# A change to a kernel

A Trainium2 kernel in Tile for eight cores. Each change is traced through the code before it is run; then its result is given, and at the end why.

## The kernel

This version passes the check below.

~~~python
import numpy as np
import ml_dtypes
from concourse import mybir
BF = mybir.dt.bfloat16
F32 = mybir.dt.float32
AF = mybir.ActivationFunctionType
ALU = mybir.AluOpType
AX = mybir.AxisListType
ET = mybir.EngineType
NB, T, D = 2, 37, 128
NT = NB * T
NH, NKV = 8, 4
E = 256
R8 = ("core_a", "core_b", "hbm")
def input_shard_spec():
    return {
        "x": (R8, None, None, None),
        "L0_ffn_routed_up": (R8, None, None),
        "L0_ffn_routed_down": (R8, None, None),
    }
def _constants():
    c = np.zeros((128, 4 * NT), np.float32)
    inv = 1.0 / 10000.0 ** (np.arange(0, D, 2, dtype=np.float32) / D)
    pos = np.tile(np.arange(T, dtype=np.float32), NB)
    ang = np.outer(np.concatenate([inv, inv]), pos)
    quarter = float(D) ** -0.25
    c[:, 0:NT] = np.cos(ang) * quarter
    sign = np.where(np.arange(D) < D // 2, -1.0, 1.0)[:, None]
    c[:, NT:2 * NT] = np.sin(ang) * sign * quarter
    t = np.arange(NT)
    ok = (t[:, None] // T == t[None, :] // T) & (t[None, :] <= t[:, None])
    c[:NT, 2 * NT:3 * NT] = np.where(ok, 0.0, -1e30)
    s = t % T
    sel = np.zeros((128, NT), np.float32)
    sel[s, t] = 1.0
    sel[T, s == 0] = 1.0
    sel[T + 1, s > 0] = 1.0
    c[:, 3 * NT:] = sel
    return c.astype(ml_dtypes.bfloat16)
def kernel(tc, ins, outs):
    nc = tc.nc
    consts = nc.inline_tensor(_constants(), name="vit_consts")
    x = ins["x"]
    out_rows = outs[0][:, :, :].rearrange("(r b) s f -> (b s) r f", r=8)
    with tc.sbuf_pool(name="w", bufs=1) as wp, tc.sbuf_pool(name="a", bufs=1) as ap, \
            tc.psum_pool(name="hp", bufs=1) as hpool, tc.psum_pool(name="tp", bufs=2) as tpool, \
            tc.psum_pool(name="ps", bufs=4) as pp:
        ident_t = ap.tile([128, 128], BF, name="ident")
        nc.gpsimd.memset(ident_t[:], 1.0)
        nc.gpsimd.affine_select(ident_t[:], ident_t[:], pattern=[[-1, 128]], compare_op=ALU.is_equal, fill=0.0, base=0, channel_multiplier=1)
        ident = ident_t[:]
        Wz = ap.tile([128, 256], BF, name="Wz")
        nc.vector.memset(Wz[:], 0.0)
        R = wp.tile([128, E], BF, name="R")
        nc.vector.memset(R[:], 0.0)
        RW = wp.tile([128, E], BF, name="RW")
        nc.vector.memset(RW[:], 0.0)
        epsb = ap.tile([NT, 1], F32, name="epsb")
        nc.vector.memset(epsb[:], 1e-5)
        ones = ap.tile([NT, 128], BF, name="ones")
        nc.vector.memset(ones[:], 1.0)
        XT = ap.tile([128, 2, 3, NT], BF, name="XT")
        nc.vector.memset(XT[:], 0.0)
        Xr = ap.tile([128, 2, 6, 8, 16], BF, name="Xr")
        nc.vector.memset(Xr[:], 0.0)
        X = wp.tile([36, 1536], BF, name="X")
        nc.sync.dma_start(out=X[:], in_=x[:, :, :, :].rearrange("b c (hp p) w -> (b c hp) (p w)", hp=6))
        W = [wp.tile([128, 2, 256], BF, name=f"W{c}") for c in range(3)]
        Wd = ins["L0_tok_W"][:, :].rearrange("(a p) d -> p a d", p=128)
        for c in range(3):
            (nc.scalar, nc.sync)[c % 2].dma_start(out=W[c][:], in_=Wd[:, :, c * 256:(c + 1) * 256])
        nc.gpsimd.dma_start(out=R[0:T, :], in_=ins["L0_tok_pos_embedding"][0, :, :])
        nc.gpsimd.dma_start(out=R[T:T + 1, :], in_=ins["L0_tok_cls_token"][0, :, :])
        nc.gpsimd.dma_start(out=R[T + 1:T + 2, :], in_=ins["L0_tok_b"][:].rearrange("(o e) -> o e", o=1))
        C = wp.tile([128, 4 * NT], BF, name="C")
        nc.sync.dma_start(out=C[:], in_=consts[:, :])
        Wk = wp.tile([128, 2, 512], BF, name="Wk")
        nc.sync.dma_start(out=Wk[:], in_=ins["L0_attn_Wk"][:, :].rearrange("(a p) d -> p a d", p=128))
        Wq = [wp.tile([128, 2, 512], BF, name=f"Wq{i}") for i in range(2)]
        Wqd = ins["L0_attn_Wq"][:, :].rearrange("(a p) d -> p a d", p=128)
        nc.sync.dma_start(out=Wq[0][:], in_=Wqd[:, :, 0:512])
        oU = wp.tile([128, 2, 256], BF, name="oU")
        nc.sync.dma_start(out=oU[:], in_=ins["L0_ffn_routed_up"][:, :, :].rearrange("r e h -> e r h"))
        nc.sync.dma_start(out=Wq[1][:], in_=Wqd[:, :, 512:1024])
        oD = wp.tile([128, 2, 256], BF, name="oD")
        nc.sync.dma_start(out=oD[:], in_=ins["L0_ffn_routed_down"][:, :, :].rearrange("r (p two) e -> p r (two e)", two=2))
        Wv = wp.tile([128, 2, 512], BF, name="Wv")
        nc.sync.dma_start(out=Wv[:], in_=ins["L0_attn_Wv"][:, :].rearrange("(a p) d -> p a d", p=128))
        nc.gpsimd.dma_start(out=RW[0:16, :], in_=ins["L0_ffn_router_w"][:, :])
        sU = wp.tile([128, 2, 256], BF, name="sU")
        nc.sync.dma_start(out=sU[:], in_=ins["L0_ffn_shared_up"][:, :, :].rearrange("r e h -> e r h"))
        sD = wp.tile([128, 2, 256], BF, name="sD")
        nc.sync.dma_start(out=sD[:], in_=ins["L0_ffn_shared_down"][:, :, :].rearrange("r (p two) e -> p r (two e)", two=2))
        Wo = wp.tile([128, 8, 256], BF, name="Wo")
        nc.sync.dma_start(out=Wo[:], in_=ins["L0_attn_Wo"][:, :].rearrange("(a p) d -> p a d", p=128))
        cs = C[:, 0:2 * NT].rearrange("p (k t) -> p k t", k=2).unsqueeze(2).to_broadcast([128, 2, 3, NT])
        mask = C[0:NT, 2 * NT:3 * NT].unsqueeze(1).to_broadcast([NT, 4, NT])
        sel = C[:, 3 * NT:4 * NT]
        UT = ap.tile([128, 8, 2, 2, 128], BF, name="UT")
        DT = ap.tile([128, 8, 2, 2, 128], BF, name="DT")
        every = ap.tile([NT, 8, E], BF, name="every")
        cc_scope = tc.collective(replica_groups=[list(range(8))], shared_outs=[UT[:], DT[:], every[:]], sems=3)
        cc = cc_scope.__enter__()
        semU, semD, semG = cc.sems
        sched = tc.manual_schedule(engines={ET.PE, ET.DVE, ET.Activation})
        sched.__enter__()
        nc.scalar.preload_act_table_set("natural_log_exp_and_others")
        H = hpool.tile([NT, E], F32, name="H")
        scratch = hpool.tile([128, 256], F32, name="scratch")
        def warm(n, cols=256):
            for _ in range(n):
                nc.tensor.matmul(scratch[:, 0:cols], lhsT=Wz[:, 0:128], rhs=Wz[:, 0:cols], start=True, stop=True)
        warm(10)
        Xv = X[:].rearrange("q (hf p w c) -> q hf p w c", hf=2, p=8, w=6)
        for hf in range(2):
            nc.vector.tensor_copy(Xr[0:36, hf].rearrange("q w p c -> q p w c"), Xv[:, hf])
        WT = ap.tile([128, 6, 256], BF, name="WT")
        def w_transposes(c):
            pw = tpool.tile([128, 2, 256], BF, name="pw", tag="tp")
            for hf in range(2):
                for eh in range(2):
                    nc.tensor.transpose(pw[:, hf, eh * 128:(eh + 1) * 128], W[c][:, eh, hf * 128:(hf + 1) * 128], ident)
            return pw
        pX = pp.tile([128, 2, 3, 2, 6, 6], BF, name="pX", tag="ps")
        def x_transposes(hf):
            for w in range(6):
                nc.tensor.transpose(pX[:, hf, :, :, w, :].rearrange("p c b h -> p b c h"), Xr[:, hf, w].rearrange("q p c -> q (p c)"), ident[:, 0:36])
        def x_evac(hf):
            nc.vector.tensor_copy(
                XT[:, hf].rearrange("p c (b t) -> p (c b) t", b=2)[:, :, 1:T].rearrange("p g (h w) -> p g h w", w=6),
                pX[:, hf].rearrange("p c b w h -> p (c b) h w"))
        def embed(k, first=False, last=False):
            nc.tensor.matmul(H[:], lhsT=XT[:, k % 2, k // 2, :], rhs=WT[:, k, :], start=first, stop=last, skip_group_check=True)
        x_transposes(0)
        pw0 = w_transposes(0)
        nc.scalar.copy(WT[:, 0:2, :], pw0[:])
        x_transposes(1)
        x_evac(0)
        pw1 = w_transposes(1)
        x_evac(1)
        nc.scalar.copy(WT[:, 2:4, :], pw1[:])
        pw2 = w_transposes(2)
        nc.vector.tensor_copy(WT[:, 4:6, :], pw2[:])
        embed(0, first=True)
        embed(1)
        embed(2)
        embed(3)
        nc.tensor.matmul(H[:], lhsT=sel, rhs=R[:], start=False, stop=False, skip_group_check=True)
        embed(4)
        embed(5, last=True)
        def layernorm(n, during_rstd, during_center):
            st = ap.tile([NT, 6], F32, name=f"st{n}")
            nc.vector.bn_stats(st[:], H[:])
            mv = ap.tile([NT, 2], F32, name=f"mv{n}")
            nc.vector.bn_aggr(mv[:], st[:])
            lv = ap.tile([NT, 1], F32, name=f"lv{n}")
            nc.scalar.activation(lv[:], mv[:, 1:2], AF.Ln, bias=epsb[:])
            rs = ap.tile([NT, 1], F32, name=f"rs{n}")
            nc.scalar.activation(rs[:], lv[:], AF.Exp, scale=-0.5)
            hc = ap.tile([NT, E], BF, name=f"hc{n}")
            nc.vector.tensor_scalar_sub(hc[:], H[:], mv[:, 0:1])
            during_rstd()
            dg = ap.tile([NT, NT], BF, name=f"dg{n}")
            nc.vector.tensor_scalar_mul(dg[:], ident[0:NT, 0:NT], rs[:])
            during_center()
            pt = pp.tile([128, 2, NT], F32, name=f"pt{n}", tag="ps")
            for c in range(2):
                nc.tensor.matmul(pt[:, c, :], lhsT=hc[:, c * 128:(c + 1) * 128], rhs=dg[:], start=True, stop=True)
            xT = ap.tile([128, 2, NT], BF, name=f"xT{n}")
            nc.scalar.copy(xT[:], pt[:])
            return xT
        def t_expert(src):
            pw = tpool.tile([128, 2, 2, 128], BF, name="pw", tag="tp")
            for r in range(2):
                for c in range(2):
                    nc.tensor.transpose(pw[:, r, c, :], src[:, r, c * 128:(c + 1) * 128], ident)
            return pw
        def rot(i, src):
            t = ap.tile([128, 2, 4, 2, 64], BF, name=f"rot{i}")
            v = src[:].rearrange("p a (h two d) -> p (a h) two d", two=2, d=64)
            tv = t[:].rearrange("p a h two d -> p (a h) two d")
            for s in range(2):
                nc.vector.tensor_copy(tv[:, :, s, :], v[:, :, 1 - s, :])
            return t[:].rearrange("p a h two d -> p a h (two d)")
        rots = []
        UTm = ap.tile([128, 2, 2, 128], BF, name="UTm")
        DTm = ap.tile([128, 2, 2, 128], BF, name="DTm")
        def ln1_fill():
            rots.append(rot(0, Wk))
        def ln1_fill2():
            rots.append(rot(1, Wq[0]))
            warm(3)
            pwU = t_expert(oU)
            nc.scalar.copy(UTm[:], pwU[:])
            warm(3)
        xT = layernorm(1, ln1_fill, ln1_fill2)
        rk, rq = rots[0], [rots[1], rot(2, Wq[1])]
        cc.remote_dma_broadcast_einops(UT[:].rearrange("p R a b c -> p R (a b c)"), UTm[:].rearrange("p a b c -> p (a b c)"), remote_sem=semU, repeat="R p f -> S p R f")
        ORDER = [(0, 1, 4), (5, 6, 7), (2, 3, 8), (9, 10, 11)]
        def head_w(hh):
            if hh < 4:
                return Wk[:].rearrange("p a (h d) -> p a h d", h=4)[:, :, hh], rk[:, :, hh]
            q, j = divmod(hh - 4, 4)
            return Wq[q][:].rearrange("p a (h d) -> p a h d", h=4)[:, :, j], rq[q][:, :, j]
        def qk(g):
            ps = pp.tile([128, 2, 3, NT], F32, name="pqk", tag="ps")
            for j, hh in enumerate(ORDER[g]):
                for r, wt in enumerate(head_w(hh)):
                    for c in range(2):
                        nc.tensor.matmul(ps[:, r, j, :], lhsT=wt[:, c, :], rhs=xT[:, c, :], start=c == 0, stop=c == 1)
            return ps
        def rope(g, ps):
            ab = ap.tile([128, 2, 3, NT], BF, name=f"ab{g}")
            nc.vector.tensor_tensor(ab[:], ps[:], cs, op=ALU.mult)
            return ab
        def kadd(g, ab):
            K = ap.tile([128, 2, NT], BF, name=f"K{g}")
            nc.gpsimd.tensor_tensor(K[:], ab[:, 0, 0:2], ab[:, 1, 0:2], op=ALU.add)
            return K
        def scores(g, abk, abq, K):
            S = pp.tile([NT, 4, NT], F32, name="S", tag="ps")
            nc.tensor.matmul(S[:], lhsT=ident[0:NT, 0:NT], rhs=mask, start=True, stop=False, skip_group_check=True)
            for j in range(4):
                a = abk[:, :, 2] if j == 0 else abq[:, :, j - 1]
                for r in range(2):
                    nc.tensor.matmul(S[:, j, :], lhsT=a[:, r], rhs=K[:, j // 2, :], start=False, stop=r == 1, skip_group_check=True)
            return S
        def softmax_max(g, S):
            nmx = ap.tile([NT, 4], F32, name=f"nmx{g}")
            nc.vector.tensor_reduce(nmx[:], S[:], axis=AX.X, op=ALU.max, negate=True)
            return nmx
        def softmax_exp(g, S, nmx):
            P = ap.tile([NT, 4, NT], BF, name=f"P{g}")
            for j in range(4):
                nc.scalar.activation(P[:, j], S[:, j], AF.Exp, bias=nmx[:, j:j + 1])
            return P
        def p_transpose(g, P):
            pP = pp.tile([NT, 4, NT], BF, name="pP", tag="ps")
            for j in range(4):
                nc.tensor.transpose(pP[:, j, :], P[:, j, :], ident[0:NT, 0:NT])
            PT = ap.tile([NT, 4, NT], BF, name=f"PT{g}")
            nc.vector.tensor_copy(PT[:], pP[:])
            return PT
        OT = ap.tile([128, NH, NT], BF, name="OT")
        def attend(g, PT):
            pR = pp.tile([128, 4, NT], F32, name="pR", tag="ps")
            nc.tensor.matmul(pR[:], lhsT=ones[:], rhs=PT[:], start=True, stop=True)
            pO = pp.tile([128, 4, NT], F32, name="pO", tag="ps")
            for j in range(2):
                kv = g * 2 + j
                nc.tensor.matmul(pO[:, 2 * j:2 * j + 2, :], lhsT=V[:, kv * 128:(kv + 1) * 128], rhs=PT[:, 2 * j:2 * j + 2, :], start=True, stop=True)
            return pR, pO
        def normalize(g, pR, pO):
            rc = ap.tile([128, 4, NT], F32, name=f"rc{g}")
            nc.vector.reciprocal(rc[:], pR[:])
            nc.vector.tensor_tensor(OT[:, g * 4:g * 4 + 4, :], pO[:], rc[:], op=ALU.mult)
        pA = qk(0)
        abA = rope(0, pA)
        KA = kadd(0, abA)
        pB = qk(1)
        abB = rope(1, pB)
        pwD = t_expert(oD)
        nc.scalar.copy(DTm[:], pwD[:])
        pC = qk(2)
        abC = rope(2, pC)
        KC = kadd(1, abC)
        cc.remote_dma_broadcast_einops(DT[:].rearrange("p R a b c -> p R (a b c)"), DTm[:].rearrange("p a b c -> p (a b c)"), remote_sem=semD, repeat="R p f -> S p R f")
        pv = pp.tile([NT, 512], F32, name="pv", tag="ps")
        for c in range(2):
            nc.tensor.matmul(pv[:], lhsT=xT[:, c, :], rhs=Wv[:, c, :], start=c == 0, stop=c == 1)
        V = ap.tile([NT, 512], BF, name="V")
        nc.scalar.copy(V[:], pv[:])
        S0 = scores(0, abA, abB, KA)
        nm0 = softmax_max(0, S0)
        pD = qk(3)
        abD = rope(3, pD)
        P0 = softmax_exp(0, S0, nm0)
        pwS = t_expert(sU)
        sUT = ap.tile([128, 2, 2, 128], BF, name="sUT")
        S1 = scores(1, abC, abD, KC)
        PT0 = p_transpose(0, P0)
        nm1 = softmax_max(1, S1)
        pR0, pO0 = attend(0, PT0)
        P1 = softmax_exp(1, S1, nm1)
        normalize(0, pR0, pO0)
        nc.scalar.copy(sUT[:], pwS[:])
        warm(2)
        pwS2 = t_expert(sD)
        for h in range(4):
            nc.tensor.matmul(H[:], lhsT=OT[:, h, :], rhs=Wo[:, h, :], start=False, stop=False, skip_group_check=True)
        PT1 = p_transpose(1, P1)
        sDT = ap.tile([128, 2, 2, 128], BF, name="sDT")
        nc.scalar.copy(sDT[:], pwS2[:])
        pr = tpool.tile([128, 2, 16], BF, name="pr", tag="tp")
        for c in range(2):
            nc.tensor.transpose(pr[:, c, :], RW[:, c * 128:(c + 1) * 128], ident[:, 0:16])
        RT = ap.tile([128, 2, 16], BF, name="RT")
        nc.scalar.copy(RT[:], pr[:])
        pR1, pO1 = attend(1, PT1)
        normalize(1, pR1, pO1)
        warm(5)
        for h in range(4, 8):
            nc.tensor.matmul(H[:], lhsT=OT[:, h, :], rhs=Wo[:, h, :], start=False, stop=h == NH - 1, skip_group_check=True)
        x2 = layernorm(2, lambda: None, lambda: warm(14))
        cc.wait_inc(semU, 16, acquire=[UT[:]])
        cc.wait_inc(semD, 16, acquire=[DT[:]])
        pl = pp.tile([NT, 16], F32, name="pl", tag="ps")
        for c in range(2):
            nc.tensor.matmul(pl[:], lhsT=x2[:, c, :], rhs=RT[:, c, :], start=c == 0, stop=c == 1)
        def up_w(e):
            return sUT[:, e - 16] if e >= 16 else UT[:, e // 2, e % 2]
        def down_w(e):
            return sDT[:, e - 16] if e >= 16 else DT[:, e // 2, e % 2]
        pu = []
        def up(g):
            p = pp.tile([128, 6, NT], F32, name="pu", tag="ps")
            for j in range(6):
                for c in range(2):
                    nc.tensor.matmul(p[:, j, :], lhsT=up_w(g * 6 + j)[:, c, :], rhs=x2[:, c, :], start=c == 0, stop=c == 1)
            pu.append(p)
        nm = ap.tile([NT, 1], F32, name="nm")
        nc.vector.tensor_reduce(nm[:], pl[:], axis=AX.X, op=ALU.max, negate=True)
        ex = ap.tile([NT, 16], F32, name="ex")
        nc.scalar.activation(ex[:], pl[:], AF.Exp, bias=nm[:])
        nc.scalar.preload_act_table(AF.Gelu)
        L = ap.tile([NT, 16], F32, name="L")
        nc.vector.tensor_copy(L[:], pl[:])
        m8 = ap.tile([NT, 8], F32, name="m8")
        nc.vector.max(m8[:], L[:])
        up(0)
        up(1)
        se = ap.tile([NT, 1], F32, name="se")
        nc.vector.reduce_sum(se[:], ex[:], axis=AX.X)
        g1 = ap.tile([NT, 16], F32, name="g1")
        nc.vector.scalar_tensor_tensor(g1[:], L[:], m8[:, 3:4], ex[:], op0=ALU.is_ge, op1=ALU.mult)
        rse = ap.tile([NT, 1], F32, name="rse")
        nc.vector.reciprocal(rse[:], se[:])
        gt = ap.tile([NT, 16], BF, name="gt")
        nc.vector.tensor_scalar_mul(gt[:], g1[:], rse[:])
        pg = [tpool.tile([128, 12, NT], BF, name="pga", tag="tp"), tpool.tile([128, 4, NT], BF, name="pgb", tag="tp")]
        def gate_ap(e):
            return pg[0][:, e] if e < 12 else pg[1][:, e - 12]
        for e in range(16):
            nc.tensor.transpose(gate_ap(e), gt[:, e:e + 1].to_broadcast([NT, 128]), ident[0:NT, 0:NT])
        up(2)
        Hp = H[:].rearrange("t (p two) -> t two p", two=2)
        act = [ap.tile([128, 6, NT], BF, name=f"act{g}") for g in range(3)]
        ag = [ap.tile([128, 6, NT], BF, name=f"ag{g}") for g in range(3)]
        def gelu(g, lo=0, hi=6):
            nc.scalar.activation(act[g][:, lo:hi], pu[g][:, lo:hi], AF.Gelu)
        def gate_mul(g):
            n = 4 if g == 2 else 6
            src = pg[1][:] if g == 2 else pg[0][:, g * 6:g * 6 + 6]
            nc.vector.tensor_tensor(ag[g][:, 0:n], src, act[g][:, 0:n], op=ALU.mult)
        def down(e, last=False):
            g, j = divmod(e, 6)
            lhs = act[g] if e >= 16 else ag[g]
            nc.tensor.matmul(Hp, lhsT=lhs[:, j, :], rhs=down_w(e), start=False, stop=last, skip_group_check=True)
        warm(6)
        gelu(0)
        gate_mul(0)
        gelu(1)
        for e in range(6):
            down(e)
        gate_mul(1)
        gelu(2, 0, 4)
        gelu(2, 4, 6)
        gate_mul(2)
        for e in range(6, 12):
            down(e)
        for e in (12, 13, 14, 15, 16):
            down(e)
        down(17, last=True)
        mine = ap.tile([NT, E], BF, name="mine")
        nc.scalar.copy(mine[:, 0:128], H[:, 0:128])
        nc.vector.tensor_copy(mine[:, 128:256], H[:, 128:256])
        sched.__exit__(None, None, None)
        cc.remote_dma_broadcast_einops(every[:], mine[:], remote_sem=semG, repeat="R p f -> S p R f")
        cc.wait_inc(semG, 16, acquire=[every[:]])
        cc_scope.__exit__(None, None, None)
        nc.sync.dma_start(out=out_rows, in_=every[:])
~~~

## The check

Each version is built for the chip and then run in the instruction-level simulator with its race detector on. The run must end, and the outputs must be finite and agree with the reference within bounds. A version can fail by a data race, a semaphore race, a deadlock, NaN or inf, wrong values, a read of memory that it has not written, or a refusal by the build. The simulator fills memory that was never written with NaN and refuses most reads of bytes that still belong to an earlier tile. Tile gives a tile its slot at its first write; tiles of one tag take their slots in the order in which the code first writes them, while other ready work may be reordered; a deadlock over slots is found when the kernel is built.

## Change 1, to the kernel above

~~~diff
--- before.py
+++ after.py
@@ -45,6 +45,7 @@
     with tc.sbuf_pool(name="w", bufs=1) as wp, tc.sbuf_pool(name="a", bufs=1) as ap, \
             tc.psum_pool(name="hp", bufs=1) as hpool, tc.psum_pool(name="tp", bufs=2) as tpool, \
             tc.psum_pool(name="ps", bufs=4) as pp:
+        nc.scalar.preload_act_table_set("natural_log_exp_and_others")
         ident_t = ap.tile([128, 128], BF, name="ident")
         nc.gpsimd.memset(ident_t[:], 1.0)
         nc.gpsimd.affine_select(ident_t[:], ident_t[:], pattern=[[-1, 128]], compare_op=ALU.is_equal, fill=0.0, base=0, channel_multiplier=1)
@@ -53,46 +54,44 @@
         nc.vector.memset(Wz[:], 0.0)
         R = wp.tile([128, E], BF, name="R")
         nc.vector.memset(R[:], 0.0)
+        Xr = ap.tile([128, 2, 6, 8, 16], BF, name="Xr")
+        nc.vector.memset(Xr[:], 0.0)
+        XT = ap.tile([128, 2, 3, NT], BF, name="XT")
+        nc.vector.memset(XT[:], 0.0)
         RW = wp.tile([128, E], BF, name="RW")
-        nc.vector.memset(RW[:], 0.0)
+        nc.gpsimd.memset(RW[:], 0.0)
         epsb = ap.tile([NT, 1], F32, name="epsb")
         nc.vector.memset(epsb[:], 1e-5)
-        ones = ap.tile([NT, 128], BF, name="ones")
-        nc.vector.memset(ones[:], 1.0)
-        XT = ap.tile([128, 2, 3, NT], BF, name="XT")
-        nc.vector.memset(XT[:], 0.0)
-        Xr = ap.tile([128, 2, 6, 8, 16], BF, name="Xr")
-        nc.vector.memset(Xr[:], 0.0)
         X = wp.tile([36, 1536], BF, name="X")
         nc.sync.dma_start(out=X[:], in_=x[:, :, :, :].rearrange("b c (hp p) w -> (b c hp) (p w)", hp=6))
         W = [wp.tile([128, 2, 256], BF, name=f"W{c}") for c in range(3)]
         Wd = ins["L0_tok_W"][:, :].rearrange("(a p) d -> p a d", p=128)
         for c in range(3):
             (nc.scalar, nc.sync)[c % 2].dma_start(out=W[c][:], in_=Wd[:, :, c * 256:(c + 1) * 256])
-        nc.gpsimd.dma_start(out=R[0:T, :], in_=ins["L0_tok_pos_embedding"][0, :, :])
-        nc.gpsimd.dma_start(out=R[T:T + 1, :], in_=ins["L0_tok_cls_token"][0, :, :])
-        nc.gpsimd.dma_start(out=R[T + 1:T + 2, :], in_=ins["L0_tok_b"][:].rearrange("(o e) -> o e", o=1))
         C = wp.tile([128, 4 * NT], BF, name="C")
-        nc.sync.dma_start(out=C[:], in_=consts[:, :])
+        nc.sync.dma_start(out=R[0:T, :], in_=ins["L0_tok_pos_embedding"][0, :, :])
+        nc.scalar.dma_start(out=R[T:T + 1, :], in_=ins["L0_tok_cls_token"][0, :, :])
+        nc.sync.dma_start(out=R[T + 1:T + 2, :], in_=ins["L0_tok_b"][:].rearrange("(o e) -> o e", o=1))
+        nc.scalar.dma_start(out=C[:], in_=consts[:, :])
         Wk = wp.tile([128, 2, 512], BF, name="Wk")
         nc.sync.dma_start(out=Wk[:], in_=ins["L0_attn_Wk"][:, :].rearrange("(a p) d -> p a d", p=128))
+        oU = wp.tile([128, 2, 256], BF, name="oU")
+        nc.sync.dma_start(out=oU[:], in_=ins["L0_ffn_routed_up"][:, :, :].rearrange("r e h -> e r h"))
         Wq = [wp.tile([128, 2, 512], BF, name=f"Wq{i}") for i in range(2)]
         Wqd = ins["L0_attn_Wq"][:, :].rearrange("(a p) d -> p a d", p=128)
         nc.sync.dma_start(out=Wq[0][:], in_=Wqd[:, :, 0:512])
-        oU = wp.tile([128, 2, 256], BF, name="oU")
-        nc.sync.dma_start(out=oU[:], in_=ins["L0_ffn_routed_up"][:, :, :].rearrange("r e h -> e r h"))
         nc.sync.dma_start(out=Wq[1][:], in_=Wqd[:, :, 512:1024])
         oD = wp.tile([128, 2, 256], BF, name="oD")
         nc.sync.dma_start(out=oD[:], in_=ins["L0_ffn_routed_down"][:, :, :].rearrange("r (p two) e -> p r (two e)", two=2))
         Wv = wp.tile([128, 2, 512], BF, name="Wv")
         nc.sync.dma_start(out=Wv[:], in_=ins["L0_attn_Wv"][:, :].rearrange("(a p) d -> p a d", p=128))
-        nc.gpsimd.dma_start(out=RW[0:16, :], in_=ins["L0_ffn_router_w"][:, :])
+        Wo = wp.tile([128, 8, 256], BF, name="Wo")
+        nc.sync.dma_start(out=Wo[:], in_=ins["L0_attn_Wo"][:, :].rearrange("(a p) d -> p a d", p=128))
+        nc.sync.dma_start(out=RW[0:16, :], in_=ins["L0_ffn_router_w"][:, :])
         sU = wp.tile([128, 2, 256], BF, name="sU")
         nc.sync.dma_start(out=sU[:], in_=ins["L0_ffn_shared_up"][:, :, :].rearrange("r e h -> e r h"))
         sD = wp.tile([128, 2, 256], BF, name="sD")
         nc.sync.dma_start(out=sD[:], in_=ins["L0_ffn_shared_down"][:, :, :].rearrange("r (p two) e -> p r (two e)", two=2))
-        Wo = wp.tile([128, 8, 256], BF, name="Wo")
-        nc.sync.dma_start(out=Wo[:], in_=ins["L0_attn_Wo"][:, :].rearrange("(a p) d -> p a d", p=128))
         cs = C[:, 0:2 * NT].rearrange("p (k t) -> p k t", k=2).unsqueeze(2).to_broadcast([128, 2, 3, NT])
         mask = C[0:NT, 2 * NT:3 * NT].unsqueeze(1).to_broadcast([NT, 4, NT])
         sel = C[:, 3 * NT:4 * NT]
@@ -104,7 +103,6 @@
         semU, semD, semG = cc.sems
         sched = tc.manual_schedule(engines={ET.PE, ET.DVE, ET.Activation})
         sched.__enter__()
-        nc.scalar.preload_act_table_set("natural_log_exp_and_others")
         H = hpool.tile([NT, E], F32, name="H")
         scratch = hpool.tile([128, 256], F32, name="scratch")
         def warm(n, cols=256):
@@ -136,13 +134,14 @@
         nc.scalar.copy(WT[:, 0:2, :], pw0[:])
         x_transposes(1)
         x_evac(0)
+        x_evac(1)
         pw1 = w_transposes(1)
-        x_evac(1)
-        nc.scalar.copy(WT[:, 2:4, :], pw1[:])
-        pw2 = w_transposes(2)
-        nc.vector.tensor_copy(WT[:, 4:6, :], pw2[:])
+        nc.vector.tensor_copy(WT[:, 2:4, :], pw1[:])
         embed(0, first=True)
         embed(1)
+        pw2 = w_transposes(2)
+        nc.scalar.copy(WT[:, 4, :], pw2[:, 0])
+        nc.vector.tensor_copy(WT[:, 5, :], pw2[:, 1])
         embed(2)
         embed(3)
         nc.tensor.matmul(H[:], lhsT=sel, rhs=R[:], start=False, stop=False, skip_group_check=True)
@@ -175,26 +174,26 @@
                 for c in range(2):
                     nc.tensor.transpose(pw[:, r, c, :], src[:, r, c * 128:(c + 1) * 128], ident)
             return pw
-        def rot(i, src):
+        def rot(i, src, eng):
             t = ap.tile([128, 2, 4, 2, 64], BF, name=f"rot{i}")
             v = src[:].rearrange("p a (h two d) -> p (a h) two d", two=2, d=64)
             tv = t[:].rearrange("p a h two d -> p (a h) two d")
             for s in range(2):
-                nc.vector.tensor_copy(tv[:, :, s, :], v[:, :, 1 - s, :])
+                eng.tensor_copy(tv[:, :, s, :], v[:, :, 1 - s, :])
             return t[:].rearrange("p a h two d -> p a h (two d)")
         rots = []
         UTm = ap.tile([128, 2, 2, 128], BF, name="UTm")
         DTm = ap.tile([128, 2, 2, 128], BF, name="DTm")
-        def ln1_fill():
-            rots.append(rot(0, Wk))
-        def ln1_fill2():
-            rots.append(rot(1, Wq[0]))
-            warm(3)
-            pwU = t_expert(oU)
+        rk = rot(0, Wk, nc.gpsimd)
+        rq = [None, None]
+        warm(4)
+        pwU = t_expert(oU)
+        def ln1_center():
+            rq[0] = rot(1, Wq[0], nc.vector)
             nc.scalar.copy(UTm[:], pwU[:])
-            warm(3)
-        xT = layernorm(1, ln1_fill, ln1_fill2)
-        rk, rq = rots[0], [rots[1], rot(2, Wq[1])]
+            warm(8)
+        xT = layernorm(1, lambda: None, ln1_center)
+        rq[1] = rot(2, Wq[1], nc.vector)
         cc.remote_dma_broadcast_einops(UT[:].rearrange("p R a b c -> p R (a b c)"), UTm[:].rearrange("p a b c -> p (a b c)"), remote_sem=semU, repeat="R p f -> S p R f")
         ORDER = [(0, 1, 4), (5, 6, 7), (2, 3, 8), (9, 10, 11)]
         def head_w(hh):
@@ -213,6 +212,10 @@
             ab = ap.tile([128, 2, 3, NT], BF, name=f"ab{g}")
             nc.vector.tensor_tensor(ab[:], ps[:], cs, op=ALU.mult)
             return ab
+        def drain(g, ps):
+            raw = ap.tile([128, 2, 3, NT], BF, name=f"raw{g}")
+            nc.scalar.copy(raw[:], ps[:])
+            return raw
         def kadd(g, ab):
             K = ap.tile([128, 2, NT], BF, name=f"K{g}")
             nc.gpsimd.tensor_tensor(K[:], ab[:, 0, 0:2], ab[:, 1, 0:2], op=ALU.add)
@@ -234,26 +237,34 @@
             for j in range(4):
                 nc.scalar.activation(P[:, j], S[:, j], AF.Exp, bias=nmx[:, j:j + 1])
             return P
+        def softmax_inverse(g, P):
+            sm = ap.tile([NT, 4], F32, name=f"sm{g}")
+            for j in range(2):
+                nc.vector.reduce_sum(sm[:, 2 * j:2 * j + 2], P[:, 2 * j:2 * j + 2], axis=AX.X)
+            ri = ap.tile([NT, 4], BF, name=f"ri{g}")
+            with nc.allow_low_precision("softmax weights are rounded to bf16"):
+                nc.vector.reciprocal(ri[:], sm[:])
+            return ri
         def p_transpose(g, P):
             pP = pp.tile([NT, 4, NT], BF, name="pP", tag="ps")
             for j in range(4):
                 nc.tensor.transpose(pP[:, j, :], P[:, j, :], ident[0:NT, 0:NT])
-            PT = ap.tile([NT, 4, NT], BF, name=f"PT{g}")
-            nc.vector.tensor_copy(PT[:], pP[:])
-            return PT
+            return pP
         OT = ap.tile([128, NH, NT], BF, name="OT")
         def attend(g, PT):
-            pR = pp.tile([128, 4, NT], F32, name="pR", tag="ps")
-            nc.tensor.matmul(pR[:], lhsT=ones[:], rhs=PT[:], start=True, stop=True)
             pO = pp.tile([128, 4, NT], F32, name="pO", tag="ps")
             for j in range(2):
                 kv = g * 2 + j
                 nc.tensor.matmul(pO[:, 2 * j:2 * j + 2, :], lhsT=V[:, kv * 128:(kv + 1) * 128], rhs=PT[:, 2 * j:2 * j + 2, :], start=True, stop=True)
-            return pR, pO
-        def normalize(g, pR, pO):
-            rc = ap.tile([128, 4, NT], F32, name=f"rc{g}")
-            nc.vector.reciprocal(rc[:], pR[:])
-            nc.vector.tensor_tensor(OT[:, g * 4:g * 4 + 4, :], pO[:], rc[:], op=ALU.mult)
+            return pO
+        def spread(g, ri):
+            pR = tpool.tile([128, 4, NT], BF, name="pR", tag="tp")
+            for j in range(4):
+                nc.tensor.transpose(pR[:, j, :], ri[:, j:j + 1].to_broadcast([NT, 128]), ident[0:NT, 0:NT])
+            return pR
+        def project(g):
+            for h in range(4 * g, 4 * g + 4):
+                nc.tensor.matmul(H[:], lhsT=OT[:, h, :], rhs=Wo[:, h, :], start=False, stop=h == NH - 1, skip_group_check=True)
         pA = qk(0)
         abA = rope(0, pA)
         KA = kadd(0, abA)
@@ -262,9 +273,12 @@
         pwD = t_expert(oD)
         nc.scalar.copy(DTm[:], pwD[:])
         pC = qk(2)
-        abC = rope(2, pC)
+        rawC = drain(2, pC)
+        abC = rope(2, rawC)
         KC = kadd(1, abC)
         cc.remote_dma_broadcast_einops(DT[:].rearrange("p R a b c -> p R (a b c)"), DTm[:].rearrange("p a b c -> p (a b c)"), remote_sem=semD, repeat="R p f -> S p R f")
+        pD = qk(3)
+        rawD = drain(3, pD)
         pv = pp.tile([NT, 512], F32, name="pv", tag="ps")
         for c in range(2):
             nc.tensor.matmul(pv[:], lhsT=xT[:, c, :], rhs=Wv[:, c, :], start=c == 0, stop=c == 1)
@@ -272,41 +286,53 @@
         nc.scalar.copy(V[:], pv[:])
         S0 = scores(0, abA, abB, KA)
         nm0 = softmax_max(0, S0)
-        pD = qk(3)
-        abD = rope(3, pD)
+        abD = rope(3, rawD)
         P0 = softmax_exp(0, S0, nm0)
+        S1 = scores(1, abC, abD, KC)
+        warm(2)
+        nm1 = softmax_max(1, S1)
+        ri0 = softmax_inverse(0, P0)
+        pP0 = p_transpose(0, P0)
+        PT0 = ap.tile([NT, 4, NT], BF, name="PT0")
+        nc.vector.tensor_copy(PT0[:], pP0[:])
+        pO0 = attend(0, PT0)
+        pR0 = spread(0, ri0)
+        P1 = softmax_exp(1, S1, nm1)
+        Rb0 = ap.tile([128, 4, NT], BF, name="Rb0")
+        nc.vector.tensor_copy(Rb0[:], pR0[:])
+        nc.vector.tensor_tensor(OT[:, 0:4, :], pO0[:], Rb0[:], op=ALU.mult)
+        warm(2)
+        pP1 = p_transpose(1, P1)
+        PT1 = ap.tile([NT, 4, NT], BF, name="PT1")
+        nc.scalar.copy(PT1[:], pP1[:])
+        ri1 = softmax_inverse(1, P1)
+        project(0)
+        pO1 = attend(1, PT1)
+        pR1 = spread(1, ri1)
+        Rb1 = ap.tile([128, 4, NT], BF, name="Rb1")
+        nc.scalar.copy(Rb1[:], pR1[:])
+        nc.vector.tensor_tensor(OT[:, 4:8, :], pO1[:], Rb1[:], op=ALU.mult)
         pwS = t_expert(sU)
         sUT = ap.tile([128, 2, 2, 128], BF, name="sUT")
-        S1 = scores(1, abC, abD, KC)
-        PT0 = p_transpose(0, P0)
-        nm1 = softmax_max(1, S1)
-        pR0, pO0 = attend(0, PT0)
-        P1 = softmax_exp(1, S1, nm1)
-        normalize(0, pR0, pO0)
         nc.scalar.copy(sUT[:], pwS[:])
-        warm(2)
-        pwS2 = t_expert(sD)
-        for h in range(4):
-            nc.tensor.matmul(H[:], lhsT=OT[:, h, :], rhs=Wo[:, h, :], start=False, stop=False, skip_group_check=True)
-        PT1 = p_transpose(1, P1)
+        project(1)
         sDT = ap.tile([128, 2, 2, 128], BF, name="sDT")
-        nc.scalar.copy(sDT[:], pwS2[:])
-        pr = tpool.tile([128, 2, 16], BF, name="pr", tag="tp")
-        for c in range(2):
-            nc.tensor.transpose(pr[:, c, :], RW[:, c * 128:(c + 1) * 128], ident[:, 0:16])
         RT = ap.tile([128, 2, 16], BF, name="RT")
-        nc.scalar.copy(RT[:], pr[:])
-        pR1, pO1 = attend(1, PT1)
-        normalize(1, pR1, pO1)
-        warm(5)
-        for h in range(4, 8):
-            nc.tensor.matmul(H[:], lhsT=OT[:, h, :], rhs=Wo[:, h, :], start=False, stop=h == NH - 1, skip_group_check=True)
-        x2 = layernorm(2, lambda: None, lambda: warm(14))
+        def ln2_center():
+            pwS2 = t_expert(sD)
+            pr = tpool.tile([128, 2, 16], BF, name="pr", tag="tp")
+            for c in range(2):
+                nc.tensor.transpose(pr[:, c, :], RW[:, c * 128:(c + 1) * 128], ident[:, 0:16])
+            nc.scalar.copy(RT[:], pr[:])
+            nc.scalar.copy(sDT[:], pwS2[:])
+            warm(9)
+        x2 = layernorm(2, lambda: None, ln2_center)
         cc.wait_inc(semU, 16, acquire=[UT[:]])
         cc.wait_inc(semD, 16, acquire=[DT[:]])
         pl = pp.tile([NT, 16], F32, name="pl", tag="ps")
         for c in range(2):
             nc.tensor.matmul(pl[:], lhsT=x2[:, c, :], rhs=RT[:, c, :], start=c == 0, stop=c == 1)
+        SLOTS = [(16, 17, 0, 1, 2, 3), (4, 5, 6, 7, 8, 9), (10, 11, 12, 13, 14, 15)]
         def up_w(e):
             return sUT[:, e - 16] if e >= 16 else UT[:, e // 2, e % 2]
         def down_w(e):
@@ -314,63 +340,60 @@
         pu = []
         def up(g):
             p = pp.tile([128, 6, NT], F32, name="pu", tag="ps")
-            for j in range(6):
+            for j, e in enumerate(SLOTS[g]):
                 for c in range(2):
-                    nc.tensor.matmul(p[:, j, :], lhsT=up_w(g * 6 + j)[:, c, :], rhs=x2[:, c, :], start=c == 0, stop=c == 1)
+                    nc.tensor.matmul(p[:, j, :], lhsT=up_w(e)[:, c, :], rhs=x2[:, c, :], start=c == 0, stop=c == 1)
             pu.append(p)
         nm = ap.tile([NT, 1], F32, name="nm")
         nc.vector.tensor_reduce(nm[:], pl[:], axis=AX.X, op=ALU.max, negate=True)
         ex = ap.tile([NT, 16], F32, name="ex")
-        nc.scalar.activation(ex[:], pl[:], AF.Exp, bias=nm[:])
+        se = ap.tile([NT, 1], F32, name="se")
+        nc.scalar.activation(ex[:], pl[:], AF.Exp, bias=nm[:], accum_out=se[:])
         nc.scalar.preload_act_table(AF.Gelu)
-        L = ap.tile([NT, 16], F32, name="L")
-        nc.vector.tensor_copy(L[:], pl[:])
         m8 = ap.tile([NT, 8], F32, name="m8")
-        nc.vector.max(m8[:], L[:])
+        nc.vector.max(m8[:], pl[:])
         up(0)
         up(1)
-        se = ap.tile([NT, 1], F32, name="se")
-        nc.vector.reduce_sum(se[:], ex[:], axis=AX.X)
         g1 = ap.tile([NT, 16], F32, name="g1")
-        nc.vector.scalar_tensor_tensor(g1[:], L[:], m8[:, 3:4], ex[:], op0=ALU.is_ge, op1=ALU.mult)
+        nc.vector.scalar_tensor_tensor(g1[:], pl[:], m8[:, 3:4], ex[:], op0=ALU.is_ge, op1=ALU.mult)
         rse = ap.tile([NT, 1], F32, name="rse")
         nc.vector.reciprocal(rse[:], se[:])
         gt = ap.tile([NT, 16], BF, name="gt")
         nc.vector.tensor_scalar_mul(gt[:], g1[:], rse[:])
-        pg = [tpool.tile([128, 12, NT], BF, name="pga", tag="tp"), tpool.tile([128, 4, NT], BF, name="pgb", tag="tp")]
-        def gate_ap(e):
-            return pg[0][:, e] if e < 12 else pg[1][:, e - 12]
-        for e in range(16):
-            nc.tensor.transpose(gate_ap(e), gt[:, e:e + 1].to_broadcast([NT, 128]), ident[0:NT, 0:NT])
-        up(2)
+        pg = [tpool.tile([128, 10, NT], BF, name="pga", tag="tp"), tpool.tile([128, 6, NT], BF, name="pgb", tag="tp")]
+        def gate(lo, hi):
+            for e in range(lo, hi):
+                dst = pg[0][:, e] if e < 10 else pg[1][:, e - 10]
+                nc.tensor.transpose(dst, gt[:, e:e + 1].to_broadcast([NT, 128]), ident[0:NT, 0:NT])
         Hp = H[:].rearrange("t (p two) -> t two p", two=2)
         act = [ap.tile([128, 6, NT], BF, name=f"act{g}") for g in range(3)]
         ag = [ap.tile([128, 6, NT], BF, name=f"ag{g}") for g in range(3)]
         def gelu(g, lo=0, hi=6):
             nc.scalar.activation(act[g][:, lo:hi], pu[g][:, lo:hi], AF.Gelu)
         def gate_mul(g):
-            n = 4 if g == 2 else 6
-            src = pg[1][:] if g == 2 else pg[0][:, g * 6:g * 6 + 6]
-            nc.vector.tensor_tensor(ag[g][:, 0:n], src, act[g][:, 0:n], op=ALU.mult)
-        def down(e, last=False):
-            g, j = divmod(e, 6)
-            lhs = act[g] if e >= 16 else ag[g]
-            nc.tensor.matmul(Hp, lhsT=lhs[:, j, :], rhs=down_w(e), start=False, stop=last, skip_group_check=True)
-        warm(6)
-        gelu(0)
+            src = (pg[0][:, 0:4], pg[0][:, 4:10], pg[1][:])[g]
+            lo = 2 if g == 0 else 0
+            nc.vector.tensor_tensor(ag[g][:, lo:6], src, act[g][:, lo:6], op=ALU.mult)
+        def down(g, lo=0, hi=6, last=False):
+            for j in range(lo, hi):
+                e = SLOTS[g][j]
+                lhs = act[g] if e >= 16 else ag[g]
+                nc.tensor.matmul(Hp, lhsT=lhs[:, j, :], rhs=down_w(e), start=False, stop=last and j == 5, skip_group_check=True)
+        warm(2)
+        up(2)
+        gate(0, 10)
+        gelu(0, 0, 2)
+        gelu(0, 2, 6)
         gate_mul(0)
         gelu(1)
-        for e in range(6):
-            down(e)
         gate_mul(1)
-        gelu(2, 0, 4)
-        gelu(2, 4, 6)
+        down(0, 0, 2)
+        gate(10, 16)
+        gelu(2)
         gate_mul(2)
-        for e in range(6, 12):
-            down(e)
-        for e in (12, 13, 14, 15, 16):
-            down(e)
-        down(17, last=True)
+        down(0, 2, 6)
+        down(1)
+        down(2, last=True)
         mine = ap.tile([NT, E], BF, name="mine")
         nc.scalar.copy(mine[:, 0:128], H[:, 0:128])
         nc.vector.tensor_copy(mine[:, 128:256], H[:, 128:256])
~~~

### Trace

1. Hunks in order.
 - The `natural_log_exp_and_others` preload moves ahead of `manual_schedule`.
 - Memsets are reordered, `RW` is zeroed on gpsimd, and `ones` is removed.
 - The loads of `R`, `RW` and `C` move to the sync and scalar queues; `oU` and `Wo` are loaded earlier.
 - Embed: `pw1` is evacuated by vector; `pw2` is split between scalar and vector, after `embed(1)`.
 - `rot` takes an engine, and `rk` is made on gpsimd; `pwU` (tag `tp`) moves before `layernorm(1)`.
 - New: `drain`, `softmax_inverse`, `spread` (`pR` in `tp`, bf16) and `project`. The `ones` matmul goes.
 - The attention tail is reordered; `pwS2` and `pr` move into `ln2_center`.
 - Experts use `SLOTS`; `accum_out=se[:]` replaces a reduce; `L` goes; `pg` is split 10 + 6.

2. Preload and removed names. All ACT functions before Gelu are Copy, Ln and Exp. The Trainium skill's activation page says one set holds exp and ln, and copy is in every set. The Gelu preload still follows the last Exp. `ones` was read only by the removed matmul in `attend`; `L` has no remaining reader; `rots` is empty and unread. Closed.

3. Loads. `R` is cleared by vector, then rows 0..36, 37 and 38 are written by three disjoint DMAs. `RW` is cleared by gpsimd, then rows 0..15 are written. Tile orders each DMA after the memset it overlaps. Could leaving the gpsimd queue be illegal? The Trainium skill's DMA page says only SWDGE may cast. The tiles are BF; `x`, `L0_attn_Wk`, `L0_tok_W` and others already go by sync into BF tiles, so those inputs are bf16. The dtypes of `L0_tok_pos_embedding`, `L0_tok_cls_token`, `L0_tok_b` and `L0_ffn_router_w` are not printed. Their former queue is also explained by loads that wait on a memset. Nothing printed gives them another dtype; a small residue stays open.

4. Embed. PE order is X half 0, `pw0`, X half 1, `pw1`, `embed(0)`, `embed(1)`, `pw2`, `embed(2)`, and so on. `embed(0)` reads `WT[:,0]` and `XT[:,0,0]`; `embed(1)` reads `XT[:,1]`, filled by `x_evac(1)`. `embed(2)` and `embed(3)` read `WT[:,2:4]` from the vector copy. `embed(4)` and `embed(5)` read indices 4 and 5, written by scalar and vector. Can the two reads of `pw2` collide in one bank? Tile serializes same-bank accesses of two engines within a tile. Do the `pw2` transposes between `embed(1)` and `embed(2)` clear H's written-bits? H is in its own `hp` bank, so no.

5. `rot(0, Wk, nc.gpsimd)` is SBUF to SBUF, bf16, over 128 x 8 x 64, legal for gpsimd. `head_w` reads `rk` and `rq`; `rq[0]` is assigned inside `layernorm(1)` and `rq[1]` before `qk(0)`. KA and KC stay on gpsimd and read vector outputs. Could a collective wait there block `rk`? Printed order puts `rk` well before both broadcasts and waits, and the UT broadcast depends on `pwU`, which needs no `rk`. Closed.

6. Slots of `tp` (2). `pw0` 0, `pw1` 1, `pw2` 0, `pwU` 1, `pwD` 0, `pR0` 1, `pR1` 0, `pwS` 1, `pwS2` 0, `pr` 1, `pga` 0, `pgb` 1. Releases in turn: `WT[:,0:2]` copy; the vector copy of `pw1`; both `pw2` copies; UTm; DTm; `Rb0`; `Rb1`; sUT; sDT; RT. Each release is earlier in its engine's order and needs only PE work earlier than the waiting write. `pgb` is first written by `gate(10, 16)`, after `pga`, and RT was copied long before.

7. Slots of `ps` (4). `pX` 0, `pt1` 1, `pA` 2, `pB` 3, `pC` 0, `pD` 1, `pv` 2, `S0` 3, `S1` 0, `pP0` 1, `pO0` 2, `pP1` 3, `pO1` 0, `pt2` 1, `pl` 2, then three `pu` in 3, 0, 1. `pD` waits on the xT copy, `pv` on rope 0, `S0` on rope 1, `S1` on `rawC`, `pP0` on `rawD`, `pO0` on the V copy, `pP1` on P0, `pO1` on P1, `pt2` on PT0, `pl` on the OT multiply, and the `pu` on PT1, the second OT multiply and the xT copy of norm 2.
 Cross-engine check of the middle: ACT runs DTm, rawC, rawD, V, P0, P1, PT1, Rb1, sUT; DVE runs rope 2, nm0, rope 3, nm1, ri0, PT0, Rb0, OT, ri1, OT. PE runs S0, S1, pP0, pO0, pR0, pP1, project 0, pO1, pR1. Every wait points backwards: nm1 needs S1, S1 needs `abD`, `abD` needs only `rawD`. No cycle.

8. Softmax. `sm` gets columns 0:2 and 2:4, all four written before the reciprocal. The bf16 reciprocal sits in `allow_low_precision`. `spread` puts `ri[t, j]` at `pR[d, j, t]`; each slice is 148 bytes, so starts are word aligned and counts even, as the PSUM page requires for 2-byte transposes. `OT = pO * Rb` is the former division, with one extra bf16 rounding, as `drain` also adds. Each multiply has one PSUM tensor input (`Rb` is SBUF). Roundings of about 2^-9 are of the size the bf16 operands already carry.

9. `project(g)` covers heads 0..3 and 4..7, stop at 7, start False throughout; columns of H are already marked by the embeds, and no matmul into another tile shares that bank.

10. Router. `accum_out` gives `se` the sum over 16 columns, written before the reciprocal. `nc.vector.max` and `scalar_tensor_tensor` read `pl` in PSUM as fp32; only one PSUM tensor input each, `m8` and `ex` being SBUF. The compare uses the same fp32 values as the max, so the fourth value still passes.

11. Experts. `SLOTS[0]` is 16, 17, 0..3: `gate_mul(0)` takes gates 0..3 into positions 2..5. Group 1 takes 4..9 from `pg[0][:, 4:10]`; group 2 takes 10..15 from `pg[1]`, six wide. `down` uses `act` for 16 and 17 only, and `ag[0][:,0:2]` is never read. The last stop is e = 15. `sUT`, `sDT` and `RT` are written before `pl` and `up(0)`. PE order `up(2)`, `gate(0,10)`, `down(0,0,2)`, `gate(10,16)`, the rest: gelu 0 needs only `up(0)`, so no wait runs forward. `pga` is 1480 bytes, `pgb` 888, `pu` 1776, all within one bank.

12. Weighing. No certain fault was met. The riskiest new access is `pR` in the two-slot `tp` tag while experts use the same slots; it closes with `nc.scalar.copy(UTm[:], pwU[:])` and `nc.scalar.copy(DTm[:], pwD[:])`, which free both slots before either spread. The open residues are the unprinted dtypes of four small inputs and the added roundings. The forecast is a pass.

Verdict before the run: it passes the check (chance of passing: 84 in 100).

### Result

The version passed the check.

## Why change 1 passed

A near version read memory that it had not written, or went out of bounds:

~~~text
concourse.bass_interp.WorkerFailure: Worker process crashed during simulation: 2 (exit code 1), 3 (exit code 1), 5 (exit code 1), 6 (exit code 1), 7 (exit code 1), 8 (exit code 1)
Worker 2 raised RuntimeError: Attempt to read data for psum tensor pgb_532 (id: 31) accessed memory that's potentially conflicting with
- pw_462 (line 172, id: 24)
(The other workers' errors are in this exception's `raised`, and on stderr.)
~~~

From that version to this one:

~~~diff
--- before.py
+++ after.py
@@ -388,8 +388,8 @@
         gelu(1)
         gate_mul(1)
+        down(0, 0, 2)
+        gate(10, 16)
         gelu(2)
         gate_mul(2)
-        down(0, 0, 2)
-        gate(10, 16)
         down(0, 2, 6)
         down(1)
~~~

The version holds because the gate broadcasts for experts 10 to 15 are written before they are read. `gate_mul(2)` takes `pg[1][:]` as its source, and the only writer of `pg[1]` is `gate(10, 16)`, which the passing code places above `gelu(2)` and `gate_mul(2)`. Tile derives dependencies from the order of the code, so the multiply waits for the six transposes.

In the near version `down(0, 0, 2)` and `gate(10, 16)` stand below `gate_mul(2)`. The multiply is then the first access to `pgb`. No earlier write exists for it to wait on, and the bytes still belong to an older tile. The message says so: reading `pgb_532` "accessed memory that's potentially conflicting with" `pw_462`. That `pw` is a tile of the same tag `tp`. Counted in the order of the `tile()` calls, `pgb` is the seventh PSUM tile after the one from `t_expert(sD)`, which fits the ids 24 and 31, so it is most likely that one; its 1024 bytes per partition cover the 888 of `pgb`. The order of `down(0, 0, 2)` is harmless: it reads `act[0]` positions 0 and 1 and `sDT`.

The deciding rule, that most reads of bytes still belonging to an earlier tile are refused, comes from the stated check, and the message shows that this read is one of them. The near order on a chip is not run.

The trace in hindsight. The forecast was right. One detail of step 6 is not borne out: it gives `pgb` the slot of `pr` and `pga` that of `pwS2`, but in the near version the message puts `pgb` over a `pw`, most likely `pwS2`; the RT copy, which frees `pr`, stands before the sDT copy, which frees `pwS2`. The forecast does not turn on it. Step 6 came nearest to the cause with "`pgb` is first written by `gate(10, 16)`", and step 11 lists the tensor-engine order, but neither sets that write against the read in `gate_mul(2)`; the trace named slot reuse by `pR` as the riskiest access instead. Recounted, `pgb` is 6 x 74 x 2 = 888 bytes and `pga` 1480, as stated. The pass settles, for the check, the open dtypes of the four small inputs in step 3, whose argument partly guessed at why they used gpsimd, and the added roundings of step 8.

To carry over. When a change splits a producer such as `gate` into two calls placed among its consumers, check for each consumer that the call writing its tile stands above it in the code.
